# A change to a kernel

A Trainium2 kernel in raw Bass. Each change is traced through the code before it is run; then its result is given, and at the end why.

## The inputs

From the reference program:

~~~python
kernel_name = 'mk_flamingo_gated_d2_seqx_r8_715ac1'
~~~

The reference program's inputs, by name, type and shape:

~~~text
x: float32 [8, 128, 256]
ctx_2048: float32 [8, 128, 256]
g_xattn: float32 [2]
g_ffn: float32 [2]
L0_xattn_Wq: float32 [256, 256]
L0_xattn_bq: float32 [256]
L0_xattn_Wk: float32 [256, 256]
L0_xattn_bk: float32 [256]
L0_xattn_Wv: float32 [256, 256]
L0_xattn_bv: float32 [256]
L0_xattn_Wo: float32 [256, 256]
L0_xattn_bo: float32 [256]
L0_ffn_router_w: float32 [256, 8]
L0_ffn_gate_w: float32 [8, 256, 512]
L0_ffn_up_w: float32 [8, 256, 512]
L0_ffn_down_w: float32 [8, 512, 256]
L1_xattn_q_w: float32 [256, 256]
L1_xattn_q_b: float32 [256]
L1_xattn_k_w: float32 [256, 256]
L1_xattn_k_b: float32 [256]
L1_xattn_v_w: float32 [256, 256]
L1_xattn_v_b: float32 [256]
L1_xattn_k_img_w: float32 [256, 256]
L1_xattn_k_img_b: float32 [256]
L1_xattn_v_img_w: float32 [256, 256]
L1_xattn_v_img_b: float32 [256]
L1_xattn_o_w: float32 [256, 256]
L1_xattn_o_b: float32 [256]
L1_xattn_norm_q_w: float32 [256]
L1_xattn_norm_k_w: float32 [256]
L1_xattn_norm_k_img_w: float32 [256]
L1_ffn_ln1_w: float32 [256]
L1_ffn_ln2_w: float32 [256]
L1_ffn_wq: float32 [256, 2048]
L1_ffn_wk: float32 [256, 2048]
L1_ffn_wv: float32 [256, 2048]
L1_ffn_wo: float32 [2048, 256]
L1_ffn_gate_w: float32 [16, 256]
L1_ffn_eg_w: float32 [16, 176, 256]
L1_ffn_eu_w: float32 [16, 176, 256]
L1_ffn_ed_w: float32 [16, 256, 176]
L1_ffn_sg_w: float32 [352, 256]
L1_ffn_su_w: float32 [352, 256]
L1_ffn_sd_w: float32 [256, 352]
~~~

## The kernel

This version passes the check below. Parts that the changes do not touch are left out, as marked.

~~~python
from contextlib import ExitStack
import concourse.bass as bass
from concourse import mybir
F32 = mybir.dt.float32
F32R = mybir.dt.float32r
BF16 = mybir.dt.bfloat16
ALU = mybir.AluOpType
ACT = mybir.ActivationFunctionType
AX = mybir.AxisListType
B, S, D = 8, 128, 256
P = 128
T = B * S
C = D // P
# ... lines 14 to 18 left out
HALF = T // 2
# ... lines 20 to 25 left out
SJ = -(-SI // P)
J1 = SJ + E1 * I1 // P
VEC = ["bv0", "bo0", "bk1", "bv1", "bo1", "nk1"]
COL = ["bk0", "bq0", "bq1", "nq1", "ln1", "ln2"]
class Chain:
    def __init__(self, eng, sem):
        self.eng, self.sem, self.base, self.n = eng, sem, 0, 0
    def link(self, ins):
        self.n += 1
        ins.then_inc(self.sem, 1)
        self.eng.wait_ge(self.sem, self.base + self.n)
# ... lines 37 to 39 left out
def after(eng, sem, n):
    if isinstance(n, int) and n <= 0:
        return
    eng.wait_ge(sem, n)
def build(nc, ctx_d, x_d, wx_d, vec_d, col_d, gate_d, rw0_d, rw1_d, moe0_d, moe1_d, attn_d, attnv_d, out_d):
    stack = ExitStack()
    with stack:
# ... lines 47 to 50 left out
        PS = stack.enter_context(nc.psum_tensor("PS", [P, 8, 512], F32))
        X = sb("X", [P, B, D])
# ... lines 53 to 57 left out
        tg = sb("tg", [P, 4])
        ident = sb("ident", [P, P])
# ... lines 60 to 64 left out
        earlier = sb("earlier", [P, P])
# ... lines 66 to 74 left out
        cols = sb("cols", [P, len(COL), C])
# ... lines 76 to 157 left out
        hhh = [sb(f"hhh{i}", [P, HALF], F32R, f) for i in range(2)]
        hhl = [sb(f"hhl{i}", [P, HALF], F32R, f) for i in range(2)]
        yT = sb("yT", [P, C, T], where=f)
# ... lines 161 to 181 left out
        wh = [sb(f"wh{i}", [P, 3 * D], F32R, g) for i in range(2)]
        wl = [sb(f"wl{i}", [P, 3 * D], F32R, g) for i in range(2)]
# ... lines 184 to 189 left out
        gate_in, vec_in, late_in, out_done = sem("gate_in"), sem("vec_in"), sem("late_in"), sem("out_done")
# ... lines 191 to 210 left out
        class f1:
# ... lines 212 to 231 left out
            w_split = sem("f1_w_split")
            g_done = sem("f1_g_done")
            u_done = sem("f1_u_done")
            d_done = sem("f1_d_done")
# ... lines 236 to 239 left out
            lo_done = sem("f1_lo_done")
            y_out = sem("f1_y_out")
            yt_done = sem("f1_yt_done")
            tile_out = sem("f1_tile_out")
        xs = [Xs(0), Xs(1)]
        class Es:
# ... lines 246 to 252 left out
            y_out = [sem("e_y_out0"), sem("e_y_out1")]
            xt_done, xt_ready, g_done, u_done, silu_done = (sem("e_" + k) for k in ("xt_done", "xt_ready", "g_done", "u_done", "silu_done"))
            h_ready, ht_done, ht_ready, d_done, y_ready = (sem("e_" + k) for k in ("h_ready", "ht_done", "ht_ready", "d_done", "y_ready"))
# ... lines 256 to 269 left out
        def barrier(eng, k):
            eng.drain().then_inc(phase_end, 1)
            eng.wait_ge(phase_end, 5 * k)
        def fill(n, bank):
            for _ in range(n):
                nc.tensor.matmul(PS[:, bank, :], zeros[:, 0:P], zeros[:, :], start=True, stop=True)
        def three(pe, out, wh_, wl_, xh_, xl_, first, last, **kw):
            nc.tensor.matmul(out, wh_, xh_, start=first, stop=False, **kw)
            nc.tensor.matmul(out, wh_, xl_, start=False, stop=False, **kw)
            return nc.tensor.matmul(out, wl_, xh_, start=False, stop=last, **kw)
# ... lines 280 to 301 left out
        def head_product(pe, h, par, which, half, si, cs=range(C)):
# ... lines 303 to 481 left out
        def xattn_act(act, L):
# ... lines 483 to 486 left out
            def copy(name, b, dst, n):
                nc.scalar.activation(dst, turn(name, b)[:, 0:n], ACT.Copy).then_inc(s.act_free, 1)
# ... lines 489 to 575 left out
        EARLY, MOST, FIRST = B // 2, B - 2, 2
        POWERS = [("ln1", 0, EARLY), ("ln1", EARLY, B), ("ln2", 0, MOST), ("ln2", MOST, B), ("ln3", 0, FIRST), ("ln3", FIRST, B),
                  ("ln4", 0, B)]
        INPUTS = [(0, 2), (2, 4), (4, MOST), (MOST, MOST + 1), (MOST + 1, B)]
        def power(pool, norm, b0=0):
            use = [(n, a) for n, a, _ in POWERS].index((norm, b0))
            b1 = POWERS[use][2]
            pool.wait_ge(stats_done, 1 + use)
            nc.gpsimd.tensor_tensor(rstd[:, b0:b1], ms[:, b0:b1], mhalf[:, b0:b1], ALU.pow).then_inc(rstd_done, 1)
        def powered(dve, norm, b0=0):
            dve.wait_ge(rstd_done, 1 + [(n, a) for n, a, _ in POWERS].index((norm, b0)))
        def input_moments(ch, k):
            b0, b1 = INPUTS[k]
# ... lines 589 to 591 left out
            nc.vector.tensor_scalar(in_ms[:, b0:b1].unsqueeze(2), mv[:, b0:b1, 1:2], 1.0 + RMS_EPS, RMS_EPS * LN_EPS, ALU.mult, ALU.add).then_inc(in_stats, 1)
        def input_power(pool, k):
            b0, b1 = INPUTS[k]
            pool.wait_ge(in_stats, k + 1)
            nc.gpsimd.tensor_tensor(in_rstd[:, b0:b1], in_ms[:, b0:b1], mhalf[:, b0:b1], ALU.pow).then_inc(in_power_done, 1)
        def input_rows(eng, b):
            eng.wait_ge(in_power_done, 1 + [b0 <= b < b1 for b0, b1 in INPUTS].index(True))
            eng_ = nc.gpsimd if b < MOST else nc.vector
            eng_.tensor_scalar(FX[:, b, :], X[:, b, :], mv[:, b, 0:1], in_rstd[:, b:b + 1], ALU.subtract, ALU.mult).then_inc(n_done if b < MOST else n_last, 1)
        def input_high(act, b):
            act.wait_ge(xs[1].turn_done, turn_no[1]["F", b] + 1)
            for c in range(C):
                m = nc.scalar.activation(tTh[:, c, b * S:(b + 1) * S], turn_bank(1, "F", b)[:, c * P:(c + 1) * P], ACT.Copy, scale=col("ln1", c))
            m.then_inc(thi_done, 1)
        def input_low(dve, b):
            dve.wait_ge(thi_done, b + 1)
            for c in range(C):
                m = nc.vector.scalar_tensor_tensor(out=tTl[:, c, b * S:(b + 1) * S], in0=turn_bank(1, "F", b)[:, c * P:(c + 1) * P], scalar=col("ln1", c),
                                                   in1=tTh[:, c, b * S:(b + 1) * S].bitcast(F32), op0=ALU.mult, op1=ALU.subtract)
            m.then_inc(xs[1].dve_free, 1)
        def moments(ch, b0, b1):
            for b in range(b0, b1):
                i = nc.vector.bn_aggr(mv[:, b, :], st[:, b, :])
            ch.link(i)
            nc.vector.tensor_scalar(ms[:, b0:b1].unsqueeze(2), mv[:, b0:b1, 1:2], LN_EPS, None, ALU.add).then_inc(stats_done, 1)
        def ln_scale(out, src, b, eng=None):
            return (eng or nc.vector).tensor_scalar(out, src, mv[:, b, 0:1], rstd[:, b:b + 1], ALU.subtract, ALU.mult)
        def xattn_dve(dve, L, ch):
# ... lines 620 to 623 left out
            def values(b):
                nc.vector.tensor_tensor(m_.v17[:, b % 3, :, 0:XD], turn("V", b)[:, 0:D].rearrange("p (h d) -> p h d", d=XD),
                                        vec("bv0").rearrange("p (h d) -> p h d", d=XD), ALU.add).then_inc(s.dve_free, 1)
            def softmax(b, g):
# ... lines 628 to 630 left out
                ch.link(nc.vector.tensor_reduce(m8, sc, AX.X, ALU.max))
                nc.vector.tensor_tensor(m_.prob[b % 2][:, 8 * g:8 * g + 8, :], sc, m8.unsqueeze(2).broadcast_to([P, 8, S]), ALU.subtract).then_inc(s.sub_done, 1)
            def normalise(b):
                o = turn("cx", b).rearrange("p (h d) -> p h d", d=32)
                ch.link(nc.vector.reciprocal(m_.rden[:, :].unsqueeze(2), o[:, :, XD:XD + 1]))
                nc.vector.tensor_tensor(m_.cx[:, :, :], o[:, :, 0:XD], m_.rden[:, :].unsqueeze(2).broadcast_to([P, XH, XD]), ALU.mult).then_inc(s.dve_free, 1)
            def query_mean(b):
                nc.vector.tensor_scalar(q_mean[:, b:b + 1], turn("Q2", b)[:, 0:1], XD / D, XD * RMS_EPS, ALU.mult, ALU.add).then_inc(s.dve_free, 1)
            def output(b):
                o = turn("O", b)
                dve.wait_ge(s.res_done, b + 1)
                nc.vector.scalar_tensor_tensor(out=X[:, b, :], in0=o[:, 0:D], scalar=tg[:, L:L + 1], in1=X[:, b, :], op0=ALU.mult, op1=ALU.add).then_inc(s.dve_free, 1)
                dve.wait_ge(s.dve_free, reads_no[L]["O", b])
                stats = nc.vector.bn_stats(st[:, b, :], X[:, b, :])
                if L and b + 1 in [b1 for _, b1 in INPUTS]:
                    ch.link(stats)
                    input_moments(ch, [b1 for _, b1 in INPUTS].index(b + 1))
                elif L == 0 and b >= MOST - 1:
# ... lines 649 to 668 left out
            for n in steps():
# ... lines 670 to 681 left out
                if n == B:
                    nc.vector.tensor_scalar(ms[:, :].unsqueeze(2), mv[:, :, 1:2], LN_EPS, None, ALU.add).then_inc(stats_done, 1)
# ... lines 684 to 693 left out
        def xattn_pool(pool, L):
            s, m_ = xs[L], xbs[L]
            def normed(b):
# ... lines 697 to 699 left out
                ln_scale(m_.xn[b % 2][:, :], X[:, b, :], b, nc.gpsimd).then_inc(s.ln_done, 1)
            def residual(b):
                pool.wait_ge(s.bo_scaled, 1)
                pool.wait_ge(s.ln_done, b + 1)
                nc.gpsimd.tensor_tensor(X[:, b, :], X[:, b, :], vec(f"bo{L}"), ALU.add).then_inc(s.res_done, 1)
            def masked_keys(b):
# ... lines 706 to 709 left out
                for odd in range(2):
                    m = nc.gpsimd.tensor_scalar(m_.k2T[b % 2][:, :, odd, :], k, pair_rows[:, odd:odd + 1], None, ALU.mult)
# ... lines 712 to 743 left out
        def xattn_sp(sp):
# ... lines 745 to 753 left out
            sp.dma_start(cols[:, :, :].rearrange("p a c -> p (a c)"), col_d).then_inc(col_in, 16)
# ... lines 755 to 759 left out
            sp.dma_start(vecs[:, 2:, :].rearrange("p a d -> p (a d)"), vec_d[2 * D:].partition_broadcast(P)).then_inc(late_in, 16)
            sp.dma_start(WX[1][:, :, :], wx_d[1]).then_inc(wx_in[1], 16)
            for b in range(CTX, B):
                expert_weights(2 * (b - CTX))
                load(b)
                expert_weights(2 * (b - CTX) + 1)
            sp.wait_ge(Es.zeroed, 1)
# ... lines 767 to 782 stand in the diff
        def moe_pe(pe):
            s = f1
            pe.wait_ge(late_in, 48)
            def logits():
                pe.wait_ge(s.t_done, 2 * C)
                for c in range(C):
                    for g in range(4):
                        m = nc.tensor.matmul(PS[32 * g:32 * g + E1, 3, 0:2 * S], rw[:, c, E0:], tT[:, c, 2 * S * g:2 * S * (g + 1)], start=(c == 0), stop=(c == C - 1))
                m.then_inc(s.lgt_done, 1)
            def logits_back():
                pe.wait_ge(s.lgt_ready, 1)
                for k in range(2):
                    m = nc.tensor.transpose(PS[:, 3, (2 + k) * S:(3 + k) * S], lgT[:, k * S:(k + 1) * S], ident[:, :])
                m.then_inc(s.lg_done, 1)
            def square_sums(half):
                pe.wait_ge(s.sq_done, 2 * half + 2)
                for t in range(4):
                    b = 4 * half + t
                    for c in range(C):
                        m = nc.tensor.matmul(PS[:, 2 + half, t * S:(t + 1) * S], yT[:, c, b * S:(b + 1) * S], ones[:, :], start=(c == 0), stop=(c == C - 1))
                m.then_inc(s.sums_done, 1)
            def scale_rows(half):
                pe.wait_ge(s.scale_done, half + 1)
                for t in range(4):
                    b = 4 * half + t
                    m = nc.tensor.matmul(PS[:, 1 + half, t * S:(t + 1) * S], rstd[:, b:b + 1].broadcast_to([P, P]), ident[:, :], start=True, stop=True)
                m.then_inc(s.scale_rows, 1)
            def product(u, half, par, mat, opening=False):
                after(pe, (s.silu_done, s.a_done)[mat], u)
                t0 = half * HALF
                for c in range(C):
# ... lines 814 to 816 left out
                    m = three(pe, PS[:, mat, :], wh[par][:, w0:w0 + P], wl[par][:, w0:w0 + P],
                              tTh[:, c, t0:t0 + HALF], tTl[:, c, t0:t0 + HALF], c == 0, c == C - 1)
# ... lines 819 to 823 left out
            fill(4, 3)
            pe.wait_ge(s.w_split, 2)
            product(0, 0, 0, 0, True)
            product(0, 0, 0, 1)
            logits()
            pe.wait_ge(s.tlo, 2 * C)
            def down(u, half, par, split):
                pe.wait_ge(s.w_split, split)
                pe.wait_ge(s.lo_done, u + 1)
                for c in range(C):
# ... lines 834 to 839 stand in the diff
                    u = 2 * j + half
                    for mat in range(2):
                        if not (is_first(j) and half == 0):
# ... lines 843 to 849 stand in the diff
                if isinstance(j, int) and j == SJ - 1:
                    pe.wait_ge(s.cw_done, 1)
# ... lines 852 to 863 stand in the diff
                act.wait_ge(wo_done, AH + half)
                for c in range(C):
                    after(act, s.weighted, (2 * half + 1) * c)
                    nc.scalar.activation(yT[:, c, half * HALF:(half + 1) * HALF], acc(half, c), ACT.Square).then_inc(s.sq_done, 1)
            for half in range(2):
                for c in range(C):
                    act.wait_ge(s.t_done, C * half + c + 1)
                    nc.scalar.activation(tTh[:, c, half * HALF:(half + 1) * HALF], tT[:, c, half * HALF:(half + 1) * HALF], ACT.Copy).then_inc(s.thi, 1)
            def tile(j, par, cnt):
                for half in range(2):
                    if is_first(j) and half:
                        act.wait_ge(s.lg_out, 1)
                        nc.scalar.activation(pr[:, :, :], lg[:, :, :], ACT.Exp).then_inc(s.ex_done, 1)
                    u = 2 * j + half
                    act.wait_ge(s.g_done, u + 1)
                    after(act, s.a_done, u - 1)
                    nc.scalar.activation(act_s[half][:, :], PS[:, 0, :], ACT.Silu).then_inc(s.silu_done, 1)
# ... lines 881 to 886 stand in the diff
                if isinstance(j, int) and j == SJ - 1:
# ... lines 888 to 894 stand in the diff
                return x.unsqueeze(2).broadcast_to([P, B, E1])
            def unit(u, half, shared, loads=None):
                dve.wait_ge(s.u_done, u + 1)
                dve.wait_ge(s.silu_done, u + 1)
                if shared:
                    v.tensor_tensor(hh[half][:, :], act_s[half][:, :], PS[:, 1, :], ALU.mult).then_inc(s.h_done, 1)
                    dve.wait_ge(s.h_done, u + 1)
                    dve.sem_inc(s.a_done, 1)
                else:
                    v.tensor_tensor(act_s[half][:, :], act_s[half][:, :], PS[:, 1, :], ALU.mult).then_inc(s.a_done, 1)
# ... lines 905 to 907 left out
                    v.tensor_tensor(hh[half][:, :], act_s[half][:, :], cwb[par][:, half * HALF:(half + 1) * HALF], ALU.mult).then_inc(s.h_done, 1)
                dve.wait_ge(s.hi_done, u + 1)
                split_lo(hhl[half][:, :], hh[half][:, :], hhh[half][:, :]).then_inc(s.lo_done, 1)
            def logits():
# ... lines 912 to 914 left out
                ch.link(v.tensor_reduce(most, scores, AX.X, ALU.max))
                v.tensor_tensor(lg[:, :, :].rearrange("p (g k) e -> p g k e", k=2), scores, most.unsqueeze(3).broadcast_to([P, 4, 2, E1]), ALU.subtract).then_inc(s.lg_out, 1)
            def probabilities():
                dve.wait_ge(s.ex_done, 1)
                ch.link(v.tensor_reduce(red[:, :], pr[:, :, :], AX.X, ALU.add))
                ch.link(v.reciprocal(red[:, :], red[:, :]))
                ch.link(v.tensor_tensor(pr[:, :, :], pr[:, :, :], wide(red[:, :]), ALU.mult))
# ... lines 922 to 926 left out
            def chosen():
# ... lines 928 to 931 left out
                ch.link(v.tensor_tensor(wk[:, :, :], wk[:, :, :], pr[:, :, :], ALU.mult))
            def weights():
                ch.link(v.tensor_reduce(red[:, :], wk[:, :, :], AX.X, ALU.add))
                ch.link(v.reciprocal(red[:, :], red[:, :]))
                v.tensor_tensor(cw[:, :, :], wk[:, :, :], wide(red[:, :]), ALU.mult).then_inc(s.cw_done, 1)
            for half in range(2):
                dve.wait_ge(wo_done, AH + half)
                for k, c in enumerate((1, 0)):
                    after(dve, s.sq_done, (2 * half + 1) * k)
                    v.tensor_scalar(tT[:, c, half * HALF:(half + 1) * HALF], acc(half, c), col("ln2", c), None, ALU.mult).then_inc(s.weighted, 1)
            dve.wait_ge(s.weighted, 4)
            for half in range(2):
                dve.wait_ge(s.sums_done, half + 1)
                v.tensor_scalar(ms[:, 4 * half:4 * half + 4].unsqueeze(2), PS[:, 2 + half, :].rearrange("p (t s) -> p t s", s=S)[:, :, 0:1], 1.0 / D, RMS_EPS, ALU.mult, ALU.add).then_inc(s.ms_done, 1)
            for half in range(2):
                cols_ = slice(half * HALF, (half + 1) * HALF)
                dve.wait_ge(s.scale_rows, half + 1)
                for c in range(C):
                    v.tensor_tensor(tT[:, c, cols_], tT[:, c, cols_], PS[:, 1 + half, :], ALU.mult).then_inc(s.t_done, 1)
# ... lines 951 to 957 left out
            with dve.Fori(0, (J1 - SJ) // 2) as i:
                for k in range(4):
                    unit(4 * i + 2 * SJ + k, k % 2, False, (1 - k // 2, i + 1))
        def moe_pool(pool):
            s = f1
            def split(j, par, a0, a1, k):
                nc.gpsimd.tensor_copy(wh[par][:, a0:a1], wraw[par][:, a0:a1]).then_inc(s.w_split, 1)
                pool_wait(pool, s.w_split, 4 * j + k + 1)
                nc.gpsimd.tensor_tensor(wl[par][:, a0:a1], wraw[par][:, a0:a1], wh[par][:, a0:a1].bitcast(F32), ALU.subtract).then_inc(s.w_split, 1)
            def tile(j, par, cnt):
                pool_wait(pool, s.w_in[par], 16 * cnt + 16)
                early = isinstance(j, int) and j < 2
                if not early:
                    pool_wait(pool, s.u_done, 2 * j - 2)
                split(j, par, 0, 2 * D, 0)
                if not early:
                    pool_wait(pool, s.d_done, 2 * j - 2)
                split(j, par, 2 * D, 3 * D, 2)
            tile(0, 0, 0)
            for half in range(2):
                b0, b1 = half * EARLY, (half + 1) * EARLY
                pool.wait_ge(s.ms_done, half + 1)
                nc.gpsimd.tensor_tensor(rstd[:, b0:b1], ms[:, b0:b1], mhalf[:, b0:b1], ALU.pow).then_inc(s.scale_done, 1)
            loop_tiles(pool, tile, 1)
        def moe_sp(sp):
            s = f1
            def weights(j):
                after(sp, s.w_split, 4 * j - 4)
                sp.dma_start(wraw[j % 2][:, :], moe1_d[j]).then_inc(s.w_in[j % 2], 16)
            def token_weights(r):
                j, (e0, left) = r + SJ, divmod(r * P, I1)
                cut = min(I1 - left, P)
                after(sp, s.h_done, 2 * j - 2 if r > 1 else 0)
# ... lines 991 to 994 left out
                    sp.dma_start(cwb[j % 2][p0:p1, :], cw_d[e].partition_broadcast(p1 - p0)).then_inc(s.cw_in[j % 2], 16)
            for j in range(SJ + 2):
                weights(j)
            sp.wait_ge(s.cwt_ready, 2)
            sp.dma_start(cw_d, cwT[:, :]).then_inc(s.cw_out, 16)
            sp.wait_ge(s.cw_out, 16)
            for r in range(J1 - SJ):
# ... lines 1002 to 1019 stand in the diff
            pairs = (SLOTS - 5) // 2
            with eng.Fori(0, pairs) as i:
                body(2 * i + 3, 1, i)
                body(2 * i + 4, 0, i)
            for j in (SLOTS - 2, SLOTS - 1):
                body(j, j % 2, pairs)
        def is_last(j):
            return isinstance(j, int) and j == SLOTS - 1
        def is_first(j):
            return isinstance(j, int) and j == 0
        def tile_rows(d, j):
            return d.rearrange("(j p) n -> j p n", p=P)[bass.ds(j, 1), :, :].rearrange("a p n -> (a p) n")
        def ffn_pe(pe):
            s = Es
            pe.wait_ge(late_in, 48)
            fill(3, 0)
            for b in range(B):
                pe.wait_ge(s.n_done, b + 1)
                after(pe, s.t_free, b - 3)
                for c in range(C):
                    m = nc.tensor.transpose(PS[:, 4 + b % 4, c * P:(c + 1) * P], FX[:, b, c * P:(c + 1) * P], ident[:, :])
# ... lines 1041 to 1046 left out
            fill(8, 0)
# ... lines 1048 to 1056 left out
            fill(7, 0)
            pe.wait_ge(s.ctx_in, 16 * C)
            pe.wait_ge(wx_in[1], 16)
            for b in range(MOST):
                after(pe, s.kv_free, 2 * b - 6)
                keys_values(b)
            def columns(par, loads):
                pe.wait_ge(s.xs_in[par], 16 * loads)
                for c in range(C):
                    m = nc.tensor.transpose(PS[:, 5, c * P:(c + 1) * P], xs_s[par][:, c * P:(c + 1) * P], ident[:, :])
                m.then_inc(s.xt_done, 1)
            def up(e, par, mat, done):
# ... lines 1069 to 1071 left out
                m.then_inc(done, 1)
            def turn_hidden(j):
                pe.wait_ge(s.h_ready, j + 1)
                for k in range(I0 // P):
                    m = nc.tensor.transpose(PS[:, 4, k * P:(k + 1) * P], hs[:, k * P:(k + 1) * P], ident[:, :])
                m.then_inc(s.ht_done, 1)
            def down(j, par):
                e = pe.value_load(ex[0:1, bass.ds(j, 1)], min_val=0, max_val=E0 - 1)
                pe.wait_ge(s.ht_ready, j + 1)
                w = WE[:, bass.ds(e, 1), 2 * C * I0:EW].rearrange("p a (k n) -> p (a k) n", n=D)
                for k in range(I0 // P):
                    m = nc.tensor.matmul(PS[:, 6 + par, 0:D], hT[:, k, :], w[:, k, :], start=(k == 0), stop=(k == I0 // P - 1))
                m.then_inc(s.d_done, 1)
            def tile(j, par, i):
# ... lines 1086 to 1093 left out
                if not is_first(j):
                    down(j - 1, 1 - par)
# ... lines 1096 to 1098 left out
            fill(10, 0)
            columns(0, 1)
            fill(2, 0)
            slots(pe, tile)
            turn_hidden(SLOTS - 1)
            down(SLOTS - 1, (SLOTS - 1) % 2)
            for b in range(MOST, B):
                keys_values(b)
            for b in range(B):
                if b == MOST:
                    pe.wait_ge(s.kt_free, 3)
                    fill(15, 2)
                pe.wait_ge(s.k1_ready, 1 if b < MOST else 2)
                after(pe, s.kt_free, b - 3)
                for c in range(C):
                    m = nc.tensor.transpose(PS[:, b % 4, c * P:(c + 1) * P], K1[:, b, c * P:(c + 1) * P], ident[:, :])
                m.then_inc(s.kt_done, 1)
        def key_columns(act, b0, b1):
            for b in range(b0, b1):
                act.wait_ge(Es.kt_done, b + 1)
                nc.scalar.activation(K1[:, b, :], PS[:, b % 4, 0:D], ACT.Copy).then_inc(Es.kt_free, 1)
        def ffn_act(act):
            s = Es
            for b in range(B):
                act.wait_ge(s.t_done, b + 1)
                nc.scalar.activation(rT[:, :, b * S:(b + 1) * S], column_bank(b), ACT.Copy).then_inc(s.t_free, 1)
            act.wait_ge(s.lg_done, 1)
            nc.scalar.activation(rexp[:, :, :].rearrange("p b e -> p (b e)"), PS[:, 2, 0:B * E0], ACT.Exp, scale=-1.0).then_inc(s.ex_done, 1)
            def columns(j, par):
                act.wait_ge(s.xt_done, j + 1)
                nc.scalar.activation(xsT[par][:, :, :].rearrange("p c s -> p (c s)"), PS[:, 5, 0:D], ACT.Copy).then_inc(s.xt_ready, 1)
            def hidden_columns(j):
                act.wait_ge(s.ht_done, j + 1)
                nc.scalar.activation(hT[:, :, :].rearrange("p k s -> p (k s)"), PS[:, 4, :], ACT.Copy).then_inc(s.ht_ready, 1)
# ... lines 1133 to 1145 left out
        def normalise_keys(dve, b0, b1, group):
            dve.wait_ge(Es.krs_done, group)
            for b in range(b0, b1):
                i = nc.vector.scalar_tensor_tensor(out=K1[:, b, :], in0=K1[:, b, :], scalar=krs8[:, b:b + 1], in1=vec("nk1"), op0=ALU.mult, op1=ALU.mult)
            i.then_inc(Es.k1_ready, 1)
        def add_experts(dve, ch, b):
            dve.wait_ge(Es.gathered[b], 16)
            ch.link(nc.vector.scalar_tensor_tensor(out=X[:, b, :], in0=FX[:, b, :], scalar=rmax[:, b:b + 1], in1=X[:, b, :], op0=ALU.mult, op1=ALU.add))
            stats = nc.vector.bn_stats(st[:, b, :], X[:, b, :])
            if b in (FIRST - 1, B - 1):
                ch.link(stats)
        def ffn_dve(dve, ch):
            s, v = Es, nc.vector
            powered(dve, "ln2")
            for b in range(B):
                if b == MOST:
                    powered(dve, "ln2", MOST)
                ln_scale(FX[:, b, :], X[:, b, :], b).then_inc(s.n_done, 1)
# ... lines 1164 to 1169 left out
            ch.link(v.tensor_scalar(rexp[:, :, :], rexp[:, :, :], 1.0, None, ALU.add))
            ch.link(v.reciprocal(route[:, :, :], rexp[:, :, :]))
            ch.link(v.tensor_reduce(rmax[:, :], route[:, :, :], AX.X, ALU.max))
            ch.link(v.tensor_tensor(rexp[:, :, :], route[:, :, :], rmax[:, :].unsqueeze(2).broadcast_to([P, B, E0]), ALU.is_equal))
            ch.link(v.tensor_tensor(rexp[:, :, :], rexp[:, :, :], rank8[:, :].unsqueeze(1).broadcast_to([P, B, E0]), ALU.mult))
            ch.link(v.tensor_reduce(rfirst[:, :], rexp[:, :, :], AX.X, ALU.max))
# ... lines 1176 to 1178 left out
            ch.link(v.tensor_tensor(sums_to[0][:, 4:, :], tokens_hot, hot[:, 0:B, :], ALU.add))
            ch.link(v.tensor_tensor(sums_to[1][:, 4:, :], sums_to[0][:, 4:, :], sums_to[0][:, 2:B + 2, :], ALU.add))
            v.tensor_tensor(sums_to[2][:, 4:, :], sums_to[1][:, 4:, :], sums_to[1][:, 0:B, :], ALU.add).then_inc(s.sums_done, 1)
            ch.link(v.tensor_scalar(rmax[:, :], rmax[:, :], tg[:, 2:3], None, ALU.mult))
            dve.wait_ge(s.place_done, 1)
            ch.link(v.tensor_copy(place[:, :, :].rearrange("p b e -> p (b e)"), PS[:, 3, 0:(B + 1) * E0]))
            ch.link(v.tensor_scalar(starts[:, :], place[:, B, :], 1.0 / P, None, ALU.mult))
            ch.link(v.tensor_tensor(more_than[:, :, :], starts[:, :].unsqueeze(2).broadcast_to([P, E0, B]),
                                    expert_ids[:, :].unsqueeze(1).broadcast_to([P, E0, B]), ALU.is_gt))
            ch.link(v.tensor_reduce(tiles_of[:, :], more_than[:, :, :], AX.X, ALU.add))
            ch.link(v.tensor_tensor(more_than[:, :, :], upto[:, :, :], tiles_of[:, :].unsqueeze(1).broadcast_to([P, E0, E0]), ALU.mult))
# ... lines 1190 to 1201 left out
            def keys_values(b0, b1):
                for b in range(b0, b1):
                    dve.wait_ge(s.kv_done, b + 1)
                    v.tensor_tensor(K1[:, b, :], kv_bank(b)[:, 0:D], vec("bk1"), ALU.add).then_inc(s.kv_free, 1)
                    v.tensor_tensor(V1[:, b, :, 0:XD], kv_bank(b)[:, D:2 * D].rearrange("p (h d) -> p h d", d=XD),
                                    vec("bv1").rearrange("p (h d) -> p h d", d=XD), ALU.add).then_inc(s.kv_free, 1)
# ... lines 1208 to 1213 left out
            v.tensor_tensor(scaled_bq[:, :], cols[:, 2, :], cols[:, 3, :], ALU.mult).then_inc(bias_done, 1)
            v.tensor_scalar(vec("bo1"), vec("bo1"), tg[:, 1:2], None, ALU.mult).then_inc(xs[1].bo_scaled, 1)
# ... lines 1216 to 1218 left out
            def output_rows(j, par, stores):
                dve.wait_ge(s.d_done, j + 1)
                after(dve, s.y_out[par], 16 * stores)
                v.tensor_copy(y_s[par][:, :], PS[:, 6 + par, 0:D]).then_inc(s.y_ready, 1)
            def tile(j, par, i):
                dve.wait_ge(s.u_done, j + 1)
                dve.wait_ge(s.silu_done, j + 1)
                v.tensor_tensor(hs[:, :], gs[par][:, :], PS[:, 2 + par, :], ALU.mult).then_inc(s.h_ready, 1)
# ... lines 1227 to 1232 left out
        def ffn_pool(pool):
# ... lines 1234 to 1240 left out
            def keys_power(b0, b1, group):
                pool.wait_ge(s.kms_done, group)
                nc.gpsimd.tensor_tensor(krs8[:, b0:b1], kms8[:, b0:b1], mhalf[:, b0:b1], ALU.pow).then_inc(s.krs_done, 1)
            keys_power(0, MOST, 1)
            for par in range(2):
                pool.wait_ge(s.y_out[par], 16 * ((SLOTS + 1 - par) // 2))
# ... lines 1247 to 1252 left out
        def ffn_sp(sp):
# ... lines 1254 to 1256 left out
            def store(j, par):
                sp.wait_ge(s.y_ready, j + 1)
                sp.dma_start(tile_rows(ys_d, j), y_s[par][:, :]).then_inc(s.y_out[par], 16)
# ... lines 1260 to 1275 left out
        def attn_pe(pe):
# ... lines 1277 to 1331 left out
            def residual(b0, b1):
                pe.wait_ge(z_done, b1)
# ... lines 1334 to 1374 left out
        def attn_act(act):
            def copy(dst, half, r, si, done):
                act.wait_ge(ring_done, r + 1)
                nc.scalar.activation(dst[:, half * HALF:(half + 1) * HALF], PS[:, si % 4, :], ACT.Copy).then_inc(done, 1)
# ... lines 1379 to 1384 left out
            def values(k, place, r, si):
                act.wait_ge(ring_done, r + 1)
                nc.scalar.activation(v4[:, place:place + 2, 2 * k * S:(2 * k + 2) * S].rearrange("p s (t d) -> p s t d", d=AD),
                                     PS[:, si % 4, :].rearrange("p (t s d) -> p s t d", s=2, d=AD), ACT.Copy).then_inc(ring_act, 1)
            def head(h, place, last=False, makes_values=True):
                par, n, late = place % 2, 1 - place % 2, 2 if last else 0
                r, si = PRE_RING + h * PER_RING - late, PRE_RING - late
                at, vt = (2, 4) if last else (6, 10 if makes_values else 8)
                for half in range(2):
                    exps(h, half)
                    if not last:
# ... lines 1396 to 1413 left out
            with act.Fori(0, LOOPS) as i:
# ... lines 1415 to 1419 left out
        def attn_dve(dve, ch):
            v = nc.vector
            def keys(dst, half, r, si):
                dve.wait_ge(ring_done, r + 1)
                v.tensor_copy(dst[:, half * HALF:(half + 1) * HALF], PS[:, si % 4, :]).then_inc(ring_dve, 1)
            def low_part(h, half, si):
                dve.wait_ge(ahi_done, 2 * h + half + 1)
                cols = slice(half * HALF, (half + 1) * HALF)
                split_lo(oTl[:, cols], PS[:, si % 4, :], oTh[:, cols]).then_inc(ring_dve, 1)
            def mask(h, half, r, si, d):
                dve.wait_ge(ring_done, r + 1)
                part = sm[:, 4 * half:4 * half + 4, :]
                v.tensor_tensor(part, PS[:, si % 4, :].rearrange("p (t s) -> p t s", s=S),
                                causal[:, :].unsqueeze(1).broadcast_to([P, 4, S]), ALU.add).then_inc(ring_dve, 1)
                dve.wait_ge(ring_dve, d + 1)
                m4 = nmx[:, 4 * half:4 * half + 4]
                ch.link(v.tensor_reduce(m4, part, AX.X, ALU.max))
                v.tensor_scalar(m4, m4, -(AD ** -0.5), None, ALU.mult).then_inc(masked, 1)
            def norm(h, half):
# ... lines 1439 to 1442 left out
                v.tensor_tensor(part, part, r4.unsqueeze(2).broadcast_to([P, 4, S]), ALU.mult).then_inc(norm_done, 1)
            def head(h, par, last=False, with_values=True):
                n, late = 1 - par, 2 if last else 0
                r, si, d = PRE_RING + h * PER_RING - late, PRE_RING - late, PRE_RD + PER_R * h
                step, vt = (1, 4) if last else (2, 10 if with_values else 8)
# ... lines 1448 to 1451 left out
                if not last:
# ... lines 1453 to 1461 left out
            with dve.Fori(0, LOOPS) as i:
# ... lines 1463 to 1469 left out
        def attn_pool(pool):
            def split(h, par, dst, src, n, k):
# ... lines 1472 to 1474 left out
            def value_weights(m):
                pool_wait(pool, av_in, 16 * m + 16)
                if isinstance(m, int) and m == 1:
                    pool_wait(pool, ring_done, PRE_RING)
                elif not (isinstance(m, int) and m == 0):
# ... lines 1480 to 1483 left out
            def head(h, par, cnt, first=False, pair=None):
# ... lines 1485 to 1487 left out
                split(h, par, 0, 0, 2 * D, 0)
# ... lines 1489 to 1492 left out
                split(h, par, 2 * D, 2 * D, D, 2)
# ... lines 1494 to 1503 left out
            nc.gpsimd.affine_select(out=causal[:, :], in_=causal[:, :], compare_op=ALU.is_ge, fill=NEG, base=0,
# ... lines 1505 to 1507 left out
            for b in range(B):
                ln_scale(Z[:, b, :], X[:, b, :], b, nc.gpsimd).then_inc(z_done, 1)
            with pool.Fori(1, AH // 2 - 1) as i:
# ... lines 1511 to 1514 left out
        def attn_sp(sp):
            def load(par, src):
                sp.dma_start(araw[par][:, :], src).then_inc(aw_in[par], 16)
            def load_values(m):
                after(sp, av_split, 2 * m)
# ... lines 1520 to 1524 left out
            sp.wait_ge(Es.d_done, SLOTS)
# ... lines 1526 to 1529 left out
            with sp.Fori(1, AH // 2 - 1) as i:
# ... lines 1531 to 1534 left out
        def _(sp):
            for half in range(2):
                b0 = half * B // 2
                sp.dma_start(X[:, b0:b0 + B // 2, :], x_d[b0:b0 + B // 2].rearrange("b s d -> s b d")).then_inc(x_in[half], 16)
            sp.dma_start(gates[:, :], gate_d.partition_broadcast(P)).then_inc(gate_in, 16)
            xattn_sp(sp)
            barrier(sp, 1)
# ... lines 1542 to 1551 stand in the diff
            gp.memset(ident[:, :], 0.0).then_inc(pool_chain, 1)
            for m in (head_rows, earlier, ones):
                gp.memset(m[:, :], 1.0).then_inc(pool_chain, 1)
            pool.wait_ge(pool_chain, 4)
            gp.affine_select(out=earlier[:, :], in_=earlier[:, :], compare_op=ALU.is_ge, fill=0.0, base=-1,
                             pattern=[[1, P]], channel_multiplier=-1).then_inc(pool_chain, 1)
            gp.affine_select(out=ident[:, :], in_=ident[:, :], compare_op=ALU.not_equal, fill=1.0, base=0,
                             pattern=[[-1, P]], channel_multiplier=1).then_inc(const_done, 1)
            gp.affine_select(out=head_rows[:, :], in_=head_rows[:, :], compare_op=ALU.is_ge, fill=0.0, base=0,
                             pattern=[[-XD, HT]], channel_multiplier=1).then_inc(const_done, 1)
            pool.wait_ge(const_done, 2)
            gp.affine_select(out=head_rows[:, :], in_=head_rows[:, :], compare_op=ALU.is_ge, fill=0.0, base=XD - 1,
# ... lines 1564 to 1572 left out
        def _(act):
            act.wait_ge(gate_in, 16)
            nc.scalar.activation(tg[:, :], gates[:, :], ACT.Tanh).then_inc(tg_done, 1)
            act.wait_ge(pairs_done, 1)
            xattn_act(act, 0)
            barrier(act, 1)
            ffn_act(act)
# ... lines 1580 to 1586 stand in the diff
            xattn_pe(pe, 0)
            barrier(pe, 1)
            ffn_pe(pe)
            xattn_pe(pe, 1)
            attn_pe(pe)
            moe_pe(pe)
        @block.vector
        def _(dve):
# ... lines 1595 to 1610 left out
            v.tensor_reduce(pair_rows[:, :], head_rows[:, :].rearrange("p (a k) -> p k a", k=2), AX.X, ALU.add).then_inc(pairs_done, 1)
            dve.wait_ge(x_in[0], 16)
            for b in range(EARLY):
                i = v.bn_stats(st[:, b, :], X[:, b, :])
# ... lines 1615 to 1617 left out
            for b in range(EARLY, B):
                i = v.bn_stats(st[:, b, :], X[:, b, :])
# ... lines 1620 to 1623 left out
            v.tensor_tensor(masked_bk[:, :, :], cols[:, 0, :].unsqueeze(2).broadcast_to([P, C, 2]), pair_rows[:, :].unsqueeze(1).broadcast_to([P, C, 2]), ALU.mult).then_inc(bias_done, 1)
            dve.wait_ge(vec_in, 16)
            dve.wait_ge(tg_done, 1)
            v.tensor_scalar(vec("bo0"), vec("bo0"), tg[:, 0:1], None, ALU.mult).then_inc(xs[0].bo_scaled, 1)
# ... lines 1628 to 1631 left out
            for b in range(B):
                add_experts(dve, ch, b)
                if b == FIRST - 1:
                    moments(ch, 0, FIRST)
                    normalise_keys(dve, MOST, B, 2)
                if b >= B - FIRST:
                    powered(dve, "ln3")
                    ln_scale(xb1.xn[b - B + FIRST][:, :], X[:, b - B + FIRST, :], b - B + FIRST).then_inc(xs[1].ln_done, 1)
            moments(ch, FIRST, B)
            xattn_dve(dve, 1, ch)
# ... lines 1642 to 1650 stand in the diff
    from concourse.bass_utils import run_bass_kernel_spmd
    a = {k: np.asarray(v) for k, v in inputs.items()}
    def columns(m):
        return m.reshape(C, P, -1).transpose(1, 0, 2)
    def cross(k, v, q, o):
        return columns(np.concatenate([m.T for m in (k, v, q, o)], axis=1))
    def expert_tiles(gate, up, down, J):
        pad = ((0, J * P - gate.shape[0]), (0, 0))
        g, u, d = (np.pad(m, pad) for m in (gate, up, down))
        cols = [m.reshape(J, P, C, P).transpose(0, 3, 2, 1).reshape(J, P, D) for m in (g, u)]
        return np.concatenate(cols + [d.reshape(J, P, D)], axis=2)
# ... lines 1662 to 1664 left out
    arrays = {
# ... lines 1666 to 1677 left out
        "moe1": np.concatenate([
            expert_tiles(a["L1_ffn_sg_w"], a["L1_ffn_su_w"], a["L1_ffn_sd_w"].T, SJ),
            expert_tiles(a["L1_ffn_eg_w"].reshape(-1, D), a["L1_ffn_eu_w"].reshape(-1, D),
                         a["L1_ffn_ed_w"].transpose(0, 2, 1).reshape(-1, D), J1 - SJ)]),
# ... lines 1682 to 1690 left out
~~~

## The check

Each version is built for the chip and then run in the instruction-level simulator with its race detector on. The run must end, and the outputs must be finite and agree with the reference within bounds. A version can fail by a data race, a semaphore race, a deadlock, NaN or inf, wrong values, a read of memory that it has not written, or a refusal by the build. The simulator fills memory that was never written with NaN and refuses most reads of bytes that still belong to an earlier tile.

## Change 1, to the kernel above

~~~diff
--- before.py
+++ after.py
@@ -767,16 +767,24 @@
             sp.dma_start(xs_d.rearrange("(j p) n -> p j n", p=P), zeros[:, 0:D].bitcast(F32).unsqueeze(1).broadcast_to([P, SLOTS, D])).then_inc(Es.zero_in, 16)
         def column_bank(b):
             return PS[:, 4 + b % 4, 0:D].rearrange("p (c s) -> p c s", c=C)
-        def loop_tiles(eng, body, j0=0):
+        def loop_tiles(eng, body, j0=0, last=0):
             for j in range(j0, SJ):
                 body(j, j % 2, j // 2)
-            with eng.Fori(0, (J1 - SJ) // 2) as i:
+            n = (J1 - SJ) // 2
+            with eng.Fori(0, n - last) as i:
                 body(2 * i + SJ, 1, i + 1)
                 body(2 * i + SJ + 1, 0, i + 2)
+            if last:
+                body(J1 - 2, 1, n)
+                body(J1 - 1, 0, n + 1)
         def is_shared(j):
             return isinstance(j, int) and j < SJ
         def acc(half, c):
             return PS[:, 4 + 2 * half + c, :]
+        def is_last_tile(j):
+            return isinstance(j, int) and j == J1 - 1
+        def row_bank(b, n=1):
+            return PS[:, 2 + b // 2, b % 2 * D:(b % 2 + n) * D]
         def open_acc():
             for i in range(2 * C):
                 nc.tensor.matmul(PS[:, 4 + i, :], zeros[:, 0:P], zeros[:, :], start=True, stop=False, skip_group_check=True)
@@ -834,6 +842,19 @@
                     w0 = 2 * D + c * P
                     m = three(pe, acc(half, c), wh[par][:, w0:w0 + P], wl[par][:, w0:w0 + P], hhh[half][:, :], hhl[half][:, :], False, True, skip_group_check=True)
                 m.then_inc(s.d_done, 1)
+            def sums_in_rows(half):
+                pe.wait_ge(s.y_out, C * half + C)
+                for b in range(4 * half, 4 * half + 4):
+                    for c in range(C):
+                        nc.tensor.matmul(row_bank(b)[:, c * P:(c + 1) * P], yT[:, c, b * S:(b + 1) * S], ident[:, :], start=(b % 2 == 0 and c == 0), stop=False, is_transpose=True, skip_group_check=True)
+            def down_in_rows(u, half, par, split):
+                pe.wait_ge(s.w_split, split)
+                pe.wait_ge(s.lo_done, u + 1)
+                for t in range(4):
+                    cols = slice(t * S, (t + 1) * S)
+                    m = three(pe, row_bank(4 * half + t), hhh[half][:, cols], hhl[half][:, cols], wh[par][:, 2 * D:3 * D], wl[par][:, 2 * D:3 * D], False, True, skip_group_check=True)
+                    if t % 2:
+                        m.then_inc(s.yt_done, 1)
             def tile(j, par, cnt):
                 pe.wait_ge(s.w_split, 4 * j + 2)
                 for half in range(2):
@@ -843,7 +864,10 @@
                             product(u, half, par, mat)
                         if is_first(j) and half and mat == 0:
                             logits_back()
-                    if half:
+                    if half and is_last_tile(j):
+                        sums_in_rows(0)
+                        down_in_rows(u - 1, 0, par, 4 * j + 4)
+                    elif half:
                         down(u - 1, 0, par, 4 * j + 4)
                     elif not is_first(j):
                         down(u - 1, 1, 1 - par, 4 * j)
@@ -852,12 +876,9 @@
                     for b in range(B):
                         m = nc.tensor.transpose(PS[0:E1, 2 + b // 4, b % 4 * S:(b % 4 + 1) * S], cw[:, b, :], ident[:, :])
                     m.then_inc(s.ct_done, 1)
-            loop_tiles(pe, tile)
-            pe.wait_ge(s.lo_done, 2 * J1)
-            fill(5, 2)
-            rows_pe(pe, yT, s.y_out, s.yt_done, s.tile_out, 0, B // 2)
-            down(2 * J1 - 1, 1, (J1 - 1) % 2, 4 * J1)
-            rows_pe(pe, yT, s.y_out, s.yt_done, s.tile_out, B // 2)
+            loop_tiles(pe, tile, 0, 1)
+            sums_in_rows(1)
+            down_in_rows(2 * J1 - 1, 1, (J1 - 1) % 2, 4 * J1)
         def moe_act(act):
             s = f1
             for half in range(2):
@@ -881,6 +902,10 @@
                     if is_first(j) and half == 0:
                         act.wait_ge(s.lgt_done, 1)
                         nc.scalar.activation(lgT[:, :], PS[:, 3, 0:2 * S], ACT.Copy).then_inc(s.lgt_ready, 1)
+                    if is_last_tile(j):
+                        act.wait_ge(s.d_done, u - 1)
+                        for c in range(C):
+                            nc.scalar.activation(yT[:, c, half * HALF:(half + 1) * HALF], acc(half, c), ACT.Copy).then_inc(s.y_out, 1)
                     act.wait_ge(s.h_done, u + 1)
                     after(act, s.d_done, u - 1)
                     nc.scalar.activation(hhh[half][:, :], hh[half][:, :], ACT.Copy).then_inc(s.hi_done, 1)
@@ -888,7 +913,7 @@
                     act.wait_ge(s.ct_done, 1)
                     for half in range(2):
                         nc.scalar.activation(cwT[:, half * HALF:(half + 1) * HALF], PS[0:E1, 2 + half, :], ACT.Copy).then_inc(s.cwt_ready, 1)
-            loop_tiles(act, tile)
+            loop_tiles(act, tile, 0, 1)
         def moe_dve(dve, ch):
             s, v = f1, nc.vector
             def wide(x):
@@ -1002,18 +1027,6 @@
                 token_weights(r)
                 if r + SJ + 2 < J1:
                     weights(r + SJ + 2)
-        def rows_pe(pe, cols, out, done, free, b0=0, b1=B):
-            for b in range(b0, b1):
-                pe.wait_ge(out, C * (1 + b // (B // 2)))
-                after(pe, free, b - 3)
-                for c in range(C):
-                    m = nc.tensor.transpose(PS[:, b % 4, c * P:(c + 1) * P], cols[:, c, b * S:(b + 1) * S], ident[:, :])
-                m.then_inc(done, 1)
-        def acc_act(act, cols, acc_done, halves_done, out):
-            for half in range(2):
-                act.wait_ge(acc_done, halves_done[half])
-                for c in range(C):
-                    nc.scalar.activation(cols[:, c, half * HALF:(half + 1) * HALF], acc(half, c), ACT.Copy).then_inc(out, 1)
         def slots(eng, body):
             for j in range(3):
                 body(j, j % 2, (j - 3) // 2 if j % 2 else (j - 4) // 2)
@@ -1542,10 +1555,10 @@
             ffn_sp(sp)
             attn_sp(sp)
             moe_sp(sp)
-            for b in range(B):
-                sp.wait_ge(f1.tile_out, b + 1)
-                sp.dma_start(out_d[b], X[:, b, :]).then_inc(out_done, 16)
-            sp.wait_ge(out_done, 16 * B)
+            for b in range(0, B, 2):
+                sp.wait_ge(f1.tile_out, b // 2 + 1)
+                sp.dma_start(out_d[b:b + 2].rearrange("b s d -> s b d"), X[:, b:b + 2, :]).then_inc(out_done, 16)
+            sp.wait_ge(out_done, 8 * B)
         @block.gpsimd
         def _(pool):
             gp = nc.gpsimd
@@ -1580,7 +1593,6 @@
             xattn_act(act, 1)
             attn_act(act)
             moe_act(act)
-            acc_act(act, yT, f1.d_done, (2 * J1 - 1, 2 * J1), f1.y_out)
         @block.tensor
         def _(pe):
             pe.wait_ge(const_done, 2)
@@ -1642,9 +1654,9 @@
             attn_dve(dve, ch)
             s = f1
             moe_dve(dve, ch)
-            for b in range(B):
-                dve.wait_ge(s.yt_done, b + 1)
-                v.scalar_tensor_tensor(out=X[:, b, :], in0=PS[:, b % 4, 0:D], scalar=tg[:, 3:4], in1=X[:, b, :], op0=ALU.mult, op1=ALU.add).then_inc(s.tile_out, 1)
+            for b in range(0, B, 2):
+                dve.wait_ge(s.yt_done, b // 2 + 1)
+                v.scalar_tensor_tensor(out=X[:, b:b + 2, :], in0=row_bank(b, 2).rearrange("p (b d) -> p b d", b=2), scalar=tg[:, 3:4], in1=X[:, b:b + 2, :], op0=ALU.mult, op1=ALU.add).then_inc(s.tile_out, 1)
 def kernel(**inputs):
     import numpy as np
     import concourse.bacc as bacc
~~~

### Trace

1. Hunks in order.
- `loop_tiles` gains `last`: the Fori runs `n - last` trips, then `body(J1 - 2, 1, n)` and `body(J1 - 1, 0, n + 1)` follow with Python ints.
- New `is_last_tile`; new `row_bank(b, n)`, banks 2 to 5.
- New PE helpers `sums_in_rows` (reads yT, waits y_out) and `down_in_rows` (hhh, hhl, wh, wl, increments yt_done).
- PE tile: half 1 of the last tile uses them in place of `down`. The PE tail loses its `lo_done` wait, the fill, `rows_pe` and the last `down`.
- ACT tile: in the last tile acc is copied to yT, with y_out increments. `acc_act` and `rows_pe` are removed, with their waits on d_done, y_out and tile_out.
- SP: four output DMAs of two batches. DVE: four adds over two batches.

2. Loop indices. The old last trip has i = n-1, where n = (J1-SJ)//2: `body(2(n-1)+SJ, 1, n)` and `body(2(n-1)+SJ+1, 0, n+1)`. If J1-SJ is even, these are J1-2 and J1-1 with the same parities and counts. The old Fori already needed that evenness to cover every tile. Since the loop gives SJ parity 1, SJ is odd, so J1-1 is even and `(J1 - 1) % 2` is 0, matching `par`. DVE and Pool keep their full loops. Their waits on PE and ACT count u, not trips, so a different trip count on PE and ACT disturbs nothing. Do the int values switch on an unwanted branch? `j == SJ - 1` and `is_first(j)` are false for both tiles.

3. Count of d_done, with j = J1-1. Each `down` adds 1. PE tile j-1 half 1 runs `down(2j-2)`, which brings d_done to 2j-1. PE tile j half 0 runs `down(2j-1, 1, ...)`, which brings it to 2j. ACT in half 0 has u = 2j and waits for `d_done >= u - 1` = 2j-1, so acc(0,·) in banks 4 and 5 holds everything except the last tile's half 0. ACT in half 1 has u = 2j+1 and waits for 2j, so banks 6 and 7 hold everything except the last tile's half 1. Exactly those two contributions are made by `down_in_rows(u - 1, 0, ...)` and `down_in_rows(2 * J1 - 1, 1, ...)`. No term is lost or doubled.

4. Can the d_done waits hang? In half 0, ACT first waits g_done 2j+1, which PE issues after `down(2j-2)` in its own order. In half 1, g_done 2j+2 comes after `down(2j-1)`. That down needs lo_done 2j, which needs hi_done 2j from ACT's tile j-1, already issued. PE then waits y_out 2 in its half 1, and ACT supplies it in half 0 before any wait on half 1. The last `sums_in_rows(1)` needs y_out 4, from ACT half 1, whose preconditions PE has met by then. No cycle. The final d_done is 2J1-2. Pool's largest demand is 2(J1-1)-2 = 2J1-4, and ACT's `after(act, s.d_done, u - 1)` peaks at 2J1-2. Both are reached.

5. PSUM banks. `row_bank`: b = 0,1 gives bank 2; 2,3 bank 3; 4,5 bank 4; 6,7 bank 5. `b % 2 * D` gives 0 or 256, so each pair fills 512 fp32, one bank. Half 1 rows overwrite acc(0,·) in banks 4 and 5: are those still being read? `pe.wait_ge(s.y_out, C * half + C)` demands 4, past both ACT copies of half 0. Half 0 rows use banks 2 and 3, last read by ACT's cwT copies at tile SJ-1. Those precede ACT's y_out increments on a strict FIFO queue, and PE waits y_out 2. Products stay in banks 0 and 1, and `down(2j-1)` in banks 6 and 7. ACT's copy of banks 4 and 5 therefore meets no PE write.

6. Written bits. For each bank the order is b even c=0 with start, then b even c=1, b odd c=0, b odd c=1 without start. The start clears the whole 2 KiB bank's bits and sets only columns 0:128; the other three find clear bits and overwrite. Would a transpose leave its bits clear, so that the following matmul overwrites the sums? The Trainium skill's PSUM page limits that to 1- and 2-byte outputs; an fp32 transpose did set the bits. yT, ident and PS are used as fp32 here. All transposes of a half precede its matmuls, so the second start never clears a running sum, and half 1's starts fall in banks 4 and 5, not 2 and 3. The `three` calls use start False and add to the sums.

7. Shapes and algebra. A transpose has stationary `yT[:, c, b*S:...]`, [128 channels, 128 tokens], and moving ident. Thus `lhsT.T @ rhs` is [tokens, channels], placed at `c * P`. In `down_in_rows`, stationary hhh [128 hidden, 128 tokens] and moving wh[:, 2D:3D] [128, 256] give [tokens, D] = 128x256. The three terms are hhh·wh + hhh·wl + hhl·wh, the same set as in `down`. All operands are F32R and all matmul outputs are within one bank. The local `cols` slice shadows the tensor only inside the helper.

8. Operand readiness. `down_in_rows(2j, 0, par, 4j+4)` waits w_split 4J1, Pool's final count (4 per tile), and lo_done 2j+1. The tail call waits lo_done 2J1. hhh[0] is rewritten at u=2j only after d_done 2j-1, and nobody rewrites it later. The same holds for hhh[1] after 2j. No later tile overwrites wh[0].

9. yT. ACT's new copies come earlier than before, now beside the last tile. The old contents were the squares, read by `square_sums` on PE at the start of the phase, long before PE's g_done for the last tile. PE reads half 0 columns while ACT may write half 1 columns: disjoint bytes. Whether another buffer is laid over yT in region f is in left-out lines.

10. Final DVE add. yt_done rises at t = 1 and 3 in each half, total 4, and DVE waits 1, 2, 3, 4. At 1, bank 2 is complete for both batches, since PE's matmuls complete in order; PE then works in bank 3. At 3, bank 4 is complete and PE moves to 5. No bank is shared between DVE and PE. The in0 view is [P,2,256], the same shape as X[:, b:b+2, :]. There is one PSUM tensor input plus the tg pointer scalar, which is legal for VectorE.

11. Output. tile_out reaches 4 and SP waits 1 to 4. The DRAM view "s b d" is [128,2,256], matching X. Four DMAs of 16 give 64 = 8·B, the full total, so the final wait cannot be met early.

12. Removed names. `rows_pe` and `acc_act` have no remaining printed use. The left-out blocks cannot be checked. The removed `tile_out` wait guarded reuse of four rotating banks; now each pair has its own bank and no reuse occurs.

13. Weighing. No printed line yields a fault. The riskiest access is the fp32 transpose into banks 4 and 5 over old accumulators, followed by an accumulating matmul. It is closed by `pe.wait_ge(s.y_out, C * half + C)` and by the single start per bank. What stays open is the builder's acceptance of `is_transpose=True` with start False, and any overlay on yT. The forecast is a pass.

Verdict before the run: it passes the check (chance of passing: 84 in 100).

### Result

The version passed the check. It also gave the right result on a Trainium2 chip.

## Why change 1 passed

A near version failed with a data race:

~~~text
PsumBankConflict: PSUM bank conflict (core 0): DVE READ(PS) and the earlier PE WRITE(PS) both use PSUM bank 2, partitions 0-31, and nothing orders them: the earlier instruction is PE instruction #3611 and engine DVE is only synchronized with PE instructions through #3608.
Prior Instruction I-5384 :  PE Matmult out=[dt.float32@PS_set+1280:[[4096, 128], [1, 256]]] in=[dt.float32r@wh0_set+512:[[768, 128], [1, 256]], dt.float32r@hhl0_set+128:[[512, 128], [1, 128]]] start_tensor_calc=False stop_tensor_calc=True tile_size=(128, 128) tile_position=(0, 0)  update:S[f1_yt_done]++1
[cut]
~~~

From that version to this one (the hunks that bear on the fault; one other is left out):

~~~diff
--- before.py
+++ after.py
@@ -784,6 +784,6 @@
         def is_last_tile(j):
             return isinstance(j, int) and j == J1 - 1
-        def row_bank(b):
-            return PS[:, 2 + b // 2, b % 2 * D:(b % 2 + 1) * D]
+        def row_bank(b, n=1):
+            return PS[:, 2 + b // 2, b % 2 * D:(b % 2 + n) * D]
         def open_acc():
             for i in range(2 * C):
@@ -847,5 +847,5 @@
                 for b in range(4 * half, 4 * half + 4):
                     for c in range(C):
-                        nc.tensor.transpose(row_bank(b)[:, c * P:(c + 1) * P], yT[:, c, b * S:(b + 1) * S], ident[:, :])
+                        nc.tensor.matmul(row_bank(b)[:, c * P:(c + 1) * P], yT[:, c, b * S:(b + 1) * S], ident[:, :], start=(b % 2 == 0 and c == 0), stop=False, is_transpose=True, skip_group_check=True)
             def down_in_rows(u, half, par, split):
                 pe.wait_ge(s.w_split, split)
@@ -854,5 +854,6 @@
                     cols = slice(t * S, (t + 1) * S)
                     m = three(pe, row_bank(4 * half + t), hhh[half][:, cols], hhl[half][:, cols], wh[par][:, 2 * D:3 * D], wl[par][:, 2 * D:3 * D], False, True, skip_group_check=True)
-                    m.then_inc(s.yt_done, 1)
+                    if t % 2:
+                        m.then_inc(s.yt_done, 1)
             def tile(j, par, cnt):
                 pe.wait_ge(s.w_split, 4 * j + 2)
@@ -1654,7 +1655,7 @@
             s = f1
             moe_dve(dve, ch)
-            for b in range(B):
-                dve.wait_ge(s.yt_done, b + 1)
-                v.scalar_tensor_tensor(out=X[:, b, :], in0=row_bank(b), scalar=tg[:, 3:4], in1=X[:, b, :], op0=ALU.mult, op1=ALU.add).then_inc(s.tile_out, 1)
+            for b in range(0, B, 2):
+                dve.wait_ge(s.yt_done, b // 2 + 1)
+                v.scalar_tensor_tensor(out=X[:, b:b + 2, :], in0=row_bank(b, 2).rearrange("p (b d) -> p b d", b=2), scalar=tg[:, 3:4], in1=X[:, b:b + 2, :], op0=ALU.mult, op1=ALU.add).then_inc(s.tile_out, 1)
 def kernel(**inputs):
     import numpy as np
~~~

The easiest place to break is the hand-over from PE to DVE. `row_bank` puts two batches in one bank, so batches 0 and 1 share bank 2. `if t % 2:` raises `yt_done` only after the odd batch. PE completes matmuls in order, so at `dve.wait_ge(s.yt_done, b // 2 + 1)` both halves of the bank are written, and PE's later writes go to the next bank.

The near version incremented after every batch, and DVE waited for `b + 1`. At value 1 it could read batch 0 from bank 2 while PE still wrote batch 1. The message names this: the PE write at `PS_set+1280` is 2·512+256, batch 1's half of bank 2, and DVE is ordered only through #3608 against #3611. The columns differ, but the message and the Trainium skill's PSUM page both count conflicts by bank and 32-partition quadrant.

The sums survive because only `start=(b % 2 == 0 and c == 0)` clears the bank's bits, before any of the row products is added there. The near version used plain `nc.tensor.transpose` per piece; if each of those starts a group, a later one would clear earlier pieces' bits and the products would overwrite those sums. That is likely. Half 1's overwrite of banks 4 and 5 is held back by `pe.wait_ge(s.y_out, C * half + C)`, which demands 4.

The trace in hindsight. The forecast was right. Step 10 decided it: four `yt_done` increments, each after a full bank, keep DVE and PE in different banks; the near version failed exactly there. Step 6 closed the written-bit risk. Step 13 ranked the transposes riskiest, while the printed failure concerns a signal raised per batch instead of per pair. The pass settles the builder's acceptance of `is_transpose=True` with start False. Step 9 rested on left-out lines for any buffer laid over yT; the simulator found no conflict there, and the chip's right result comes from its own run.

To carry over. When two output tiles in the same quadrants are packed into one PSUM bank and handed to another engine, check that the semaphore rises only after the last write to that bank, and, where sums are added after both tiles are first written, that only the bank's first write carries start.
